# A change to a kernel

A Trainium2 kernel in raw Bass for eight cores. Each change is traced through the code before it is run; then its result is given, and at the end why.

## The inputs

From the reference program:

~~~python
kernel_name = 'mk_decoder_postln_d2_seqx_r4_b2f7f0'
~~~

The reference program's inputs, by name, type and shape, before any split over the cores:

~~~text
x: float32 [2, 1024, 256]
ctx_1024: float32 [2, 77, 256]
fside_1x16xSxS2_0: float32 [1, 16, 1024, 77]
mask_Bx1xSxS2_ik1: int32 [2, 1, 1024, 77]
L0_attn_gamma_h: float32 [256]
L0_attn_wq_h: float32 [256, 512]
L0_attn_wkv_h: float32 [256, 1024]
L0_attn_wo_h: float32 [512, 256]
L0_attn_ln_g: float32 [256]
L0_attn_ln_b: float32 [256]
L0_attn_wqkv_l: float32 [256, 1536]
L0_attn_wo_l: float32 [512, 256]
L0_attn_rt_q: float32 [256]
L0_attn_rt_kv: float32 [256]
L0_xattn_Wq: float32 [256, 256]
L0_xattn_bq: float32 [256]
L0_xattn_Wk: float32 [256, 256]
L0_xattn_bk: float32 [256]
L0_xattn_Wv: float32 [256, 256]
L0_xattn_bv: float32 [256]
L0_xattn_Wo: float32 [256, 256]
L0_ffn_fast_b: float32 [16, 16]
L0_ffn_w_fc: float32 [1024, 256]
L0_ffn_w_proj: float32 [256, 1024]
L0_ffn_u: float32 [1024, 16]
L0_ffn_v: float32 [16, 256]
L0_ffn_gate: float32 []
L1_attn_qkv_w: float32 [768, 256]
L1_attn_temperature: float32 [16, 1, 1]
L1_attn_proj_w: float32 [256, 256]
L1_attn_proj_b: float32 [256]
L1_xattn_w_out: float32 [256, 256]
L1_ffn_v_first: float32 [4, 512, 256]
L1_ffn_capital_shares: float32 [3]
L1_ffn_ln1_w: float32 [256]
L1_ffn_ln1_b: float32 [256]
L1_ffn_ln2_w: float32 [256]
L1_ffn_ln2_b: float32 [256]
L1_ffn_Wr: float32 [256, 256]
L1_ffn_Wv: float32 [256, 256]
L1_ffn_Wo: float32 [256, 256]
L1_ffn_Ws: float32 [256, 256]
L1_ffn_K_rwkv: float32 [2, 256, 1024]
L1_ffn_V_rwkv: float32 [2, 1024, 256]
L1_ffn_conf_rwkv: float32 [2, 256]
L1_ffn_W1: float32 [256, 256]
L1_ffn_W2: float32 [256, 256]
L1_ffn_W3: float32 [256, 256]
L1_ffn_conf_trans: float32 [256]
L1_ffn_w_diff: float32 [256]
L1_ffn_W_aff: float32 [256, 3]
L1_ffn_W_bridge: float32 [256, 256]
~~~

## The kernel

This version passes the check below. Parts that the changes do not touch are left out, as marked.

~~~python
from contextlib import ExitStack
import concourse.bass as bass
from concourse import mybir
F32 = mybir.dt.float32
FR = mybir.dt.float32r
BF16 = mybir.dt.bfloat16
I32 = mybir.dt.int32
ALU = mybir.AluOpType
ACT = mybir.ActivationFunctionType
AXX = mybir.AxisListType.X
P = 128
B, N, D = 2, 1024, 256
T = N // P
U = T // 2
DC = D // P
NC = 512
NH = N // NC
# ... lines 18 to 21 left out
PAD = 64
# ... lines 23 to 26 left out
KEYS = 256
H, DK = 16, 16
WIN = 64
S2 = 77
HG = 4
# ... lines 32 to 37 stand in the diff
WD = WP // 2
LEAD = 3
# ... lines 40 to 47 stand in the diff
FIRST_CONSTS = 4
MASK_CONSTS = 6
# ... lines 50 to 53 left out
        self.name, self.banks, self.full, self.free = name, banks, full, free
    def bank(self, k):
        return self.banks[k % len(self.banks)]
def decoder(nc, a, out):
    ctx = ExitStack()
    with ctx:
        def sb(name, cols, dt=F32, parts=P):
            return ctx.enter_context(nc.sbuf_tensor(name, [parts] + list(cols), dt))
        def sem(name):
            return ctx.enter_context(nc.semaphore(name))
        X = sb("X", [T, D])
# ... lines 65 to 67 left out
        XT = sb("XT", [2, DC, NP], FR)
        XO = sb("XO", [TO, D])
# ... lines 70 to 73 left out
        sc2 = sb("sc2", [D])
# ... lines 75 to 78 left out
        ident = sb("ident", [P])
        identb = sb("identb", [P], BF16)
        ones = sb("ones", [P])
# ... lines 82 to 87 left out
        cols = sb("cols", [32])
# ... lines 89 to 114 left out
        def overlay(name, off, cols):
            with ExitStack() as space:
                if off:
                    space.enter_context(nc.sbuf_tensor(f"before_{name}", [P, off], F32))
                return space.enter_context(nc.sbuf_tensor(name, [P] + list(cols), FR))
        XS = overlay("XS", 0, [2, T, D])
        OH = overlay("OH", 4096, [4, 2, NSEL])
        oTH = overlay("oTH", 13312, [PAIRS, N])
        oTL = XT[:].rearrange("p i c n -> p (i c n)")[:, P:P + PAIRS * N].rearrange("p (m n) -> p m n", m=PAIRS)
        woP = overlay("woP", 8192, [2, PAIRS, D])
# ... lines 125 to 134 stand in the diff
        def r(off, *dims, parts=P):
            n = 1
            for d in dims:
                n *= d
            v = R[0:parts, off:off + n]
            if len(dims) == 2:
                return v.rearrange("p (a b) -> p a b", a=dims[0])
            if len(dims) == 3:
                return v.rearrange("p (a b c) -> p a b c", a=dims[0], b=dims[1])
            if len(dims) == 4:
                return v.rearrange("p (a b c d) -> p a b c d", a=dims[0], b=dims[1], c=dims[2])
            return v
# ... lines 147 to 167 left out
        def pair_heads(k):
            return (k // 4) % DC, SILU_PAIRS[k % 4]
# ... lines 170 to 181 stand in the diff
        atR = r(31744, 3, 2, NC, parts=S2)
        atN = XN[0:S2].rearrange("p t d -> p (t d)")[:, 0:2 * NC].rearrange("p (e n) -> p e n", e=2)
        hr = r(26624, 4, NC)
        sqf = r(28672, 2, NC)
        Y = r(29696, 2, D)
        KT = R[:, 0:8192].bitcast(BF16).rearrange("p (h n) -> p h n", h=H)
        QT = R[:, 8192:8192 + H * NO // 2].bitcast(BF16).rearrange("p (h n) -> p h n", h=H)
# ... lines 189 to 198 left out
        wqkv1 = r(31232, DC, 3 * D)
# ... lines 200 to 217 left out
        PS = ctx.enter_context(nc.psum_tensor("PS", [P, 8, 512], F32))
# ... lines 219 to 221 left out
        A = ring("act_bank", [bk[i] for i in (0, 1, 2, 3)])
        V = ring("dve_bank", [bk[i] for i in (4, 5, 6, 7)])
        SR = ring("score_bank", [PS[:, i:i + 2, :] for i in (4, 6)])
        TR = ring("probT_bank", [bk[i] for i in (1, 2)])
# ... lines 226 to 240 left out
        xt_ready = sem("xt_ready")
        xth_ready = sem("xth_ready")
# ... lines 243 to 249 stand in the diff
        kb_ready = sem("kb_ready")
        kb_split = sem("kb_split")
        abs_sum = sem("abs_sum")
        wqkv_high = sem("wqkv_high")
        wqkv_split = sem("wqkv_split")
# ... lines 255 to 264 stand in the diff
        rstd_ready = sem("rstd_ready")
        xn_ready = sem("xn_ready")
# ... lines 267 to 293 left out
        dve_step = sem("dve_step")
# ... lines 295 to 297 left out
        marks = {}
# ... lines 299 to 305 left out
        ld_fc, ld_proj = sem("ld_fc"), sem("ld_proj")
        ss_ready = sem("ss_ready")
        block = ctx.enter_context(nc.Block())
        class Eng:
            def __init__(self, e):
                self.e, self.n, self.k = e, {}, 0
            def step(self):
                self.k += 1
                return 1
            def steps(self):
                return self.k
            def job(self, q):
                return self.n.get(q.name, 0)
            def bank(self, q):
                return q.bank(self.job(q) - 1)
            def take(self, q):
                self.n[q.name] = self.job(q) + 1
                return self.job(q)
            def claim(self, q):
                self.n[q.name] = self.job(q) + 1
                return self.job(q) > len(q.banks)
            def space(self, q):
                return self.job(q) - len(q.banks)
            def total(self, q, k=None):
                return self.job(q) if k is None else k
        def part(i, w, s, step=1, n=1):
# ... lines 332 to 338 left out
        def _(pe):
            mm = pe.matmul
# ... lines 341 to 343 left out
            def accumulate(dst, pairs, first=True, last=True):
                for i, (lhsT, rhs) in enumerate(pairs):
                    ins = mm(dst, lhsT, rhs, start=(first and i == 0), stop=(last and i == len(pairs) - 1))
                return ins
# ... lines 348 to 375 left out
            def xh(i, c, n):
                return XT[:, i, c, PAD + NC * n:PAD + NC * n + NC]
            def project(w, rhs):
                return [pair for c in range(DC) for pair in split3(lambda i: w(i, c), lambda i: rhs(i, c))]
            def mark(name, q):
                marks.setdefault(name, []).append(g.job(q))
# ... lines 382 to 426 left out
            for t in range(T):
# ... lines 428 to 439 left out
                for h in range(2):
                    ins = pe.transpose(s[:, 256 * h + P * (t % 2):256 * h + P * (t % 2) + P],
                                       OH[:, t % 4, 0, P * h:P * h + P].bitcast(F32), ident[:])
# ... lines 443 to 448 stand in the diff
                if g.claim(A):
                    pe.wait_ge(A.free, g.space(A))
                s = g.bank(A)
                accumulate(s[:, 0:NSEL], [(wq_h[:, c, P * m:P * m + P], xsel[:, 0, c]) for c in range(DC)])
                accumulate(s[:, NSEL:512], [(wkv_h[:, c, P * m:P * m + P], xsel[:, 1, c]) for c in range(DC)]).then_inc(A.full, 1)
            for h in range(2):
# ... lines 455 to 457 left out
                accumulate(s, [(xsel[:, 1, c, P * h:P * h + P], wkv_h[:, c, 512:1024]) for c in range(DC)]).then_inc(V.full, 1)
# ... lines 459 to 462 left out
            def scores(k):
                i = k // 2
                if g.claim(SR):
                    pe.wait_ge(SR.free, g.space(SR))
                s = g.bank(SR).rearrange("p e (j k) -> p e j k", j=2)
                for j in range(2):
                    p = 2 * (k % 2) + j
                    if i >= T:
                        for e in range(2):
                            rows = slice(DH * e, DH * e + DH)
                            ins = mm(s[:, e, j], hqT[rows, p, P * (i - T):P * (i - T) + P], hk(p)[rows], start=True, stop=True)
                        continue
                    for w in range(2):
                        q = P * i + WIN * w
                        lo = WIN if (i, w) == (0, 0) else WIN * w
                        hi = KEYS - WIN if (i, w) == (T - 1, 1) else WIN * w + 3 * WIN
                        for e in range(2):
                            rows = slice(DH * e, DH * e + DH)
# ... lines 481 to 516 left out
            def project_context():
# ... lines 518 to 525 left out
                accumulate(s[0:S2, 256:512], [(ctxT[:, c], xw[:, 2, c]) for c in range(DC)]).then_inc(V.full, 1)
# ... lines 527 to 543 left out
            for h in range(2):
                ins = accumulate(s[:, D * h:D * h + D], [(hqT[:, p, P * h:P * h + P], wo_h[:, p]) for p in range(PAIRS)])
            ins.then_inc(A.full, 1)
            mark("ho", A)
# ... lines 548 to 569 stand in the diff
                    pe.wait_ge(V.free, g.space(V))
                s = g.bank(V)
                for j in range(2):
                    t = 2 * u + j
                    accumulate(s[:, D * j:D * j + D],
                               [pair for p in range(PAIRS) for pair in split3(
                                   lambda i: (oTH, oTL)[i][:, p, P * t:P * t + P], lambda i: woP[:, i, p])], last=False)
                    if t == 0:
                        pe.wait_ge(A.free, g.total(A, marks["ho"][0]))
                    ins = accumulate(s[:, D * j:D * j + D],
                                     [(OHT[:, h, P * t:P * t + P], hoP[:, i, h]) for h in range(2) for i in range(2)], first=False)
# ... lines 581 to 598 stand in the diff
                for m in range(DC):
                    if n == 0 and m == DC - 1:
                        turn(2, X)
                        turn(3, X)
                    if g.claim(V):
                        pe.wait_ge(V.free, g.space(V))
# ... lines 605 to 610 stand in the diff
            def silu_scores(k):
                n = k // (4 * DC)
                m, heads = pair_heads(k)
                banks = []
                for _ in heads:
# ... lines 616 to 618 left out
                for i, (w, q) in enumerate(((0, qH), (0, qL), (1, qH))):
                    for s, j in zip(banks, heads):
                        rows = slice(32 * (j // 2), 32 * (j // 2) + 32)
# ... lines 622 to 645 left out
            for u in range(U):
                if u == U - 1:
                    turn(0, X)
# ... lines 649 to 651 left out
                for j in range(2):
                    t = 2 * u + j
# ... lines 654 to 662 stand in the diff
                        turn(3, X)
# ... lines 664 to 670 stand in the diff
                if u == U - 1:
                    turn(0, X)
# ... lines 673 to 675 left out
                pe.wait_ge(sq_ready, (HT * (u // 2 + 1)))
# ... lines 677 to 886 left out
        def _(sp):
            g = Eng(sp)
            for u in range(U):
                sp.dma_start(X[:, 2 * u:2 * u + 2], a["x"][256 * u:256 * u + 256, :].rearrange("(t p) d -> p t d", p=P)).then_inc(ld_x[u], 16)
            for dst, src in (
                (cols[:, 12:13], a["gate"].partition_broadcast(P)),
                (bvb[:], a["bv"].partition_broadcast(S2)),
# ... lines 894 to 898 left out
                (xw[:, 1], a["Wk0"].rearrange("(c p) n -> p c n", p=P)),
                (xw[:, 2], a["Wv0"].rearrange("(c p) n -> p c n", p=P)),
# ... lines 901 to 915 stand in the diff
                sp.dma_start(projp[32 * (h % HG):32 * (h % HG) + DK, h // HG], a["projT"][DK * h:DK * h + DK, :]).then_inc(ld_w1, 16)
            sp.dma_start(projp[DK:DK + 1, 0], a["proj_b"]).then_inc(ld_w1, 16)
            sp.wait_ge(V.full, g.total(V, marks["self"][0]))
            sp.dma_start(w_out, a["w_out"].rearrange("(c p) n -> p c n", p=P)).then_inc(ld_wout, 16)
            for t in range(TO):
                sp.dma_start(biasb[:, t], a["fside"][:, P * t:P * t + P, :].rearrange("h q k -> q h k")).then_inc(ld_bias[t], 16)
            for w in EXPERT:
                sp.dma_start(w7[:, EXPERT.index(w)], a[w].rearrange("(c p) n -> p c n", p=P)).then_inc(ld_w7, 16)
            for x in range(2):
                sp.dma_start(Krw[:, x], a["K_rwkv"][x].rearrange("(c p) n -> p c n", p=P)).then_inc(ld_exp, 16)
                sp.dma_start(Vrw[:, x], a["V_rwkv"][x].rearrange("(c p) n -> p c n", p=P)).then_inc(ld_exp, 16)
            sp.wait_ge(xn_ready, 4 * U + 5)
            sp.dma_start(out.rearrange("(t p) d -> p t d", p=P), XO[:]).then_inc(st_out, 16)
            sp.wait_ge(st_out, 16)
        @block.gpsimd
        def _(pool):
            steps = [0]
            def seq(ins):
                steps[0] += 1
                ins.then_inc(const_ready, 1)
                pool.wait_ge(const_ready, steps[0])
# ... lines 937 to 984 left out
            pool.tensor_tensor(XS[:, 1], xs, XS[:, 0].bitcast(F32), ALU.subtract).then_inc(xs_split, 1)
            pool.wait_ge(A.full, g.total(A, marks["srow"][1]))
            pool.memset(kT[:, :, 0:PAD], 0.0).then_inc(kpad_zero, 1)
            pool.memset(kT[:, :, PAD + N:NP], 0.0).then_inc(kpad_zero, 1)
            pool.wait_ge(ld_once, 16 * ONCE)
            pool.tensor_copy(xw0[:, 0], xw[:, 0]).then_inc(w_step, 1)
            pool.wait_ge(w_step, 1)
            pool.tensor_tensor(xw0[:, 1], xw[:, 0], xw0[:, 0].bitcast(F32), ALU.subtract).then_inc(xw0_split, 1)
            for k in range(WD):
                pool.wait_ge(rs_ready, (k + 1))
                i, h = k // 2, 4 * (k % 2)
                pool.tensor_tensor(E[:, i % 2, h:h + 4], E[:, i % 2, h:h + 4],
                                         rs[:, i % 2, h:h + 4].unsqueeze(2).to_broadcast([P, 4, KEYS]), ALU.mult).then_inc(e_norm, 1)
                if k == 2:
                    pool.wait_ge(ld_wheavy, 64)
                    pool.wait_ge(V.full, g.total(V, marks["hv"][0]))
# ... lines 1001 to 1003 left out
                if 4 <= k < 6:
                    for p in (2 * k - 8, 2 * k - 7):
                        pool.wait_ge(wo_high, p + 1)
                        pool.tensor_tensor(woP[:, 1, p], wo_l[:, p], woP[:, 0, p].bitcast(F32), ALU.subtract).then_inc(wo_split, 1)
                if k % 2 == 1 and 0 <= k // 2 - 1 < T:
# ... lines 1009 to 1015 stand in the diff
            for u in range(U):
                rstd_unit()
# ... lines 1018 to 1043 stand in the diff
                rstd_unit()
            for i in range(T + 1):
                cols_i = slice(i, i + 1) if i < T else slice(T, T + TO)
# ... lines 1047 to 1050 left out
                if i >= 1:
                    pool.wait_ge(mid_ready, i)
                    k = (i - 1) % 2
                    pool.tensor_tensor(part(k, 1, 5), heads(r1, k), part(k, 1, 3), ALU.subtract).then_inc(qs_ready, 1)
# ... lines 1055 to 1057 left out
            for k in range(2 * TO):
                t, half = k // 2, slice(8 * (k % 2), 8 * (k % 2) + 8)
                pool.wait_ge(mx_ready, k + 1)
                pool.tensor_tensor(SC[:, t, half], SC[:, t, half], mx[:, t, half].unsqueeze(2).to_broadcast([P, 8, S2]), ALU.subtract).then_inc(sc_shift, 1)
# ... lines 1062 to 1064 left out
            pool.tensor_tensor(XO[:], XO[:], XP, ALU.add).then_inc(x2_ready, 1)
# ... lines 1066 to 1068 left out
        def _(act):
# ... lines 1070 to 1087 left out
            def evac_scaled(u):
# ... lines 1089 to 1092 left out
                for plain in (True, False):
                    for c in range(DC):
                        dst = xy[:, u % 2, c] if plain else XT[:, 0, c, PAD + 256 * u:PAD + 256 * u + 256]
                        ins = act.activation(dst, s[:, c], ACT.Identity, scale=cols[:, c:c + 1], bias=cols[:, 2 + c:3 + c])
                ins.then_inc(A.free, 1)
            def evac_T(u):
                k = turned[0]
                turned[0] += 1
                job = marks["turn"][U + k]
# ... lines 1102 to 1120 left out
            for n in range(NH):
                for m in range(PAIRS):
                    act.wait_ge(A.full, g.take(A))
                    act.activation(qT[:, m, NC * n:NC * n + NC], g.bank(A), ACT.Copy, scale=DH ** -0.5).then_inc(A.free, 1)
                for m in range(PAIRS):
                    act.wait_ge(A.full, g.take(A))
                    act.activation(kT[:, m, PAD + NC * n:PAD + NC * n + NC], g.bank(A), ACT.Copy).then_inc(A.free, 1)
                if n == 0:
                    act.wait_ge(rn0_ready, 1)
                    for t in range(T):
                        act.activation(XS[:, 0, t], X[:, t], ACT.Copy, scale=rn0[:, t:t + 1]).then_inc(xs_high, 1)
            act.wait_ge(V.free, 1)
            for t in range(T + 1):
                act.wait_ge(V.full, t + 2)
                act.activation(V1[:, t], V.bank(t + 1), ACT.Copy).then_inc(V.free, 1)
            act.wait_ge(V.full, g.total(V, marks["v1"][0]))
# ... lines 1137 to 1140 left out
            for u in range(U):
                act.wait_ge(A.full, g.take(A))
# ... lines 1143 to 1148 stand in the diff
                act.activation(hqT[:, m], s[:, 0:NSEL], ACT.Copy, scale=DH ** -0.5)
                act.activation(hk(m), s[:, NSEL:2 * NSEL], ACT.Copy).then_inc(A.free, 1)
            def window_exp(k):
                i, h = k // 2, 4 * (k % 2)
                if i >= 2:
                    act.wait_ge(TR.full, g.total(TR, PAIRS * (i - 2) + 2 * (k % 2) + 2))
                act.wait_ge(SR.full, g.take(SR))
                s = g.bank(SR).rearrange("p e (j k) -> p e j k", j=2)
# ... lines 1157 to 1162 left out
                ins.then_inc(SR.free, 1)
            def window_out(i):
                g.take(OR)
                act.wait_ge(pt_used, PAIRS * (i + 1))
                s = g.bank(OR).rearrange("p (m q) -> p m q", m=PAIRS)
                if i < T:
# ... lines 1169 to 1171 left out
                    act.activation(oTH[:, :, P * i:P * i + P], s, ACT.Copy).then_inc(OR.free, 1)
                else:
                    act.activation(hqT[:, :, P * (i - T):P * (i - T) + P], s, ACT.Copy).then_inc(OR.free, 1)
# ... lines 1175 to 1177 left out
                if k >= 2 and k % 2 == 0:
                    window_out(k // 2 - 1)
# ... lines 1180 to 1199 stand in the diff
                        evac_T(2)
                        evac_T(3)
                    job = marks["q"][DC * n + m]
# ... lines 1203 to 1219 stand in the diff
                        evac_T(3)
                    act.wait_ge(A.full, g.take(A))
# ... lines 1222 to 1228 stand in the diff
                evac_T(u)
            def squares(t):
                act.wait_ge(V.full, g.total(V, marks["qk"][t]))
                s = V.bank(marks["qk"][t] - 1)
# ... lines 1233 to 1237 left out
            def split_evac(i):
                for hh in range(2):
                    act.wait_ge(A.full, g.take(A))
                    s = g.bank(A).bitcast(BF16).rearrange("p (h n) -> p h n", h=8)
                    if i < T:
                        dst = KT[0:ROWS, 8 * hh:8 * hh + 8, P * i:P * i + P]
                    else:
                        dst = QT[0:ROWS, 8 * hh:8 * hh + 8, P * (i - T):P * (i - T) + P]
                    act.activation(dst, s[0:ROWS], ACT.Copy).then_inc(A.free, 1)
# ... lines 1247 to 1282 left out
        def _(dve):
            tt, ts, stt = dve.tensor_tensor, dve.tensor_scalar, dve.scalar_tensor_tensor
            g = Eng(dve)
            def done(ins):
                ins.then_inc(dve_step, g.step())
                dve.wait_ge(dve_step, g.steps())
# ... lines 1289 to 1329 left out
            def norm_all(dst, q=None, loaded=False, before=None, after=None, scale=None):
                for u in range(U):
                    if loaded:
                        dve.wait_ge(ld_x[u], 16)
                    if before:
                        before(u)
                    if q is not None and u == U - 1:
                        split_T(0)
                    stats(u, q, scale=scale)
                    if q is not None and u == U - 1:
                        split_T(1)
                    if u >= 1:
                        normalise(u - 1, dst)
                normalise(U - 1, dst)
                if after:
                    after()
                if q is not None:
                    split_T(2)
                    split_T(3)
# ... lines 1349 to 1366 left out
            dve.memset(cnt[:], 0.0).then_inc(dve_step, g.step())
# ... lines 1368 to 1370 left out
            dve.wait_ge(dve_step, g.steps())
            for k in range(2):
                for t in range(T):
                    me = scol[:, k, t:t + 1]
                    for i, (lo, hi, op) in enumerate(((0, P * t, ALU.is_gt), (P * t, N, ALU.is_ge))):
                        if hi > lo:
                            ts(scrap(hi - lo), Srow[:, k, lo:hi], me, 0.0, op, ALU.add,
                                       accum_out=cnt[:, k, t, i:i + 1]).then_inc(dve_step, g.step())
                    stt(scrap(P), Srow[:, k, P * t:P * t + P], me, upto[:], ALU.is_equal, ALU.mult,
                        accum_out=cnt[:, k, t, 2:3]).then_inc(dve_step, g.step())
            dve.wait_ge(dve_step, g.steps())
            dve.tensor_reduce(rank[:], cnt[:], AXX, ALU.add).then_inc(dve_step, g.step())
            for t in range(T + 1):
                g.take(V)
            dve.wait_ge(dve_step, g.steps())
            dve.wait_ge(const_ready, CONSTS)
            for t in range(T):
                if t >= 4:
                    dve.wait_ge(A.full, g.total(A, marks["oh"][t // 2 - 2]))
# ... lines 1390 to 1400 stand in the diff
            def window_max(k):
                i, h = k // 2, 4 * (k % 2)
                dve.wait_ge(SR.full, g.total(SR, k + 1))
                s = SR.bank(k).rearrange("p e (j k) -> p j e k", j=2)
                dve.tensor_reduce(nm[:, i % 2, h:h + 4].rearrange("p (j e) -> p j e", j=2), s, AXX, ALU.max,
                                  negate=True).then_inc(nm_ready, 1)
            def window_sum(k):
                i, h = k // 2, 4 * (k % 2)
                dve.wait_ge(SR.free, g.total(SR, k + 1))
                dve.reciprocal(rs[:, i % 2, h:h + 4], sm[:, i % 2, h:h + 4]).then_inc(rs_ready, 1)
            for k in range(-LEAD, WD):
                if k + LEAD < WD:
                    window_max(k + LEAD)
                if 0 <= k:
                    for j in (2 * k, 2 * k + 1):
                        if j >= 3:
                            dve.wait_ge(pt_used, j - 2)
                        dve.wait_ge(TR.full, g.take(TR))
                        dve.tensor_copy(PT[:, j % 3].rearrange("p a q -> p (a q)"), g.bank(TR)).then_inc(TR.free, 1)
# ... lines 1420 to 1427 left out
            for m in range(DC):
                ins = stt(kblk0[:, m], s[:, P * m:P * m + S2].unsqueeze(1).to_broadcast([P, 8, S2]), cols[:, 8 + m:9 + m],
                    headm[:].unsqueeze(2).to_broadcast([P, 8, S2]), ALU.add, ALU.mult)
            ins.then_inc(kb_ready, 1)
            v = s[0:S2, 256:512].rearrange("p (i e d) -> p i e d", e=2, d=DK)
            bv = bvb[:].rearrange("p (i e d) -> p i e d", e=2, d=DK)
            vp = vpad0[:].rearrange("p (i e) c -> p i e c", e=2)
            for e in range(2):
                ins = tt(vp[:, :, e, DK * e:DK * e + DK], v[:, :, e], bv[:, :, e], ALU.add)
            ins.then_inc(V.free, 1)
# ... lines 1438 to 1480 stand in the diff
            ts(maskN, maskI, 0.0, None, ALU.not_equal).then_inc(mask_ready, 1)
            dve.wait_ge(mask_ready, 1)
            def heads_out(i):
                n, m = i // DC, i % DC
                dve.wait_ge(V.full, g.take(V))
                dve.tensor_copy(oTx[:, m, NC * n:NC * n + NC], g.bank(V)).then_inc(V.free, 1)
            for k in range(SILU_UNITS):
# ... lines 1488 to 1499 stand in the diff
                tt(sqf[:, k % 2], hr[:, k % 4], hr[:, k % 4], ALU.mult).then_inc(dve_step, g.step())
                dve.wait_ge(dve_step, g.steps())
                dve.wait_ge(sqh_ready, k + 1)
                tt(SQ[:, n, 1, m], sqf[:, k % 2], SQ[:, n, 0, m].bitcast(F32), ALU.subtract).then_inc(sq_ready, 1)
            norm_all(X, V, scale=sc2)
            for u in range(U):
                own_rows, rows = XO[:].rearrange("p t d -> p (t d)"), X[:, 2 * u:2 * u + 2].rearrange("p t d -> p (t d)")
                if u == 0:
                    ins = ts(own_rows, rows, quarter[:, 0:1], None, ALU.mult)
                else:
                    ins = stt(own_rows, rows, quarter[:, u:u + 1], own_rows, ALU.mult, ALU.add)
                if u < U - 1:
                    ins.then_inc(dve_step, g.step())
                    dve.wait_ge(dve_step, g.steps())
# ... lines 1514 to 1518 left out
            ins.then_inc(dve_step, g.step())
# ... lines 1520 to 1601 left out
            def shares():
# ... lines 1603 to 1609 left out
                def step(ins):
                    ins.then_inc(dve_step, g.step())
                    dve.wait_ge(dve_step, g.steps())
# ... lines 1613 to 1696 left out
~~~

## The check

Each version is built for the chip and then run in the instruction-level simulator with its race detector on. The run must end, and the outputs must be finite and agree with the reference within bounds. A version can fail by a data race, a semaphore race, a deadlock, NaN or inf, wrong values, a read of memory that it has not written, or a refusal by the build. The simulator fills memory that was never written with NaN and refuses most reads of bytes that still belong to an earlier tile.

## Change 1, to the kernel above

~~~diff
--- before.py
+++ after.py
@@ -32,6 +32,7 @@
 HID = 1024
 HT = HID // P
 RANK = 16
+LRK = 96
 COMB = 6
 ROWS = COMB * DK + 1
 WP = PAIRS * (T + 2)
@@ -40,8 +41,6 @@
 SILU_PAIRS = ((0, 2), (4, 6), (1, 3), (5, 7))
 SILU_UNITS = NH * DC * 4
 AT_SLOTS = 4
-COMPARE_AFTER = (3, 5)
-HIGH_AFTER = 13
 EXPERT = ("Wr", "Wv", "Wo", "Ws", "W1", "W2", "W3")
 NEG = -1.0e30
 EPS = 1.0e-5
@@ -125,10 +124,14 @@
         hoP = overlay("hoP", 32256, [2, 2, D])
         qH = overlay("qH", 13312, [DC, N])
         qL = overlay("qL", 6144, [DC, N])
-        kbP = overlay("kbP", 23552, [2, DC, 8, S2])
+        kbP = overlay("kbP", 0, [2, DC, 8, S2])
         wqkvP = overlay("wqkvP", 7168, [2, DC, 3 * 512])
-        W1P = overlay("W1P", 17408, [2, DC, HID])
-        W2P = overlay("W2P", 21504, [HT, D])
+        W2P = overlay("W2P", 22016, [HT, D])
+        W1P = overlay("W1P", 24064, [DC, HID])
+        uW = overlay("uW", 18944, [HT, LRK])
+        uS = overlay("uS", 19712, [HID])
+        zW = overlay("zW", 20736, [2, DC, LRK])
+        zS = overlay("zS", 16384, [N])
         SQ = overlay("SQ", 0, [NH, 2, HT, NC])
         wkv1P = overlay("wkv1P", 24576, [2, DC, 2 * D])
         R = sb("R", [34816])
@@ -170,12 +173,12 @@
         def hk(p):
             return r(5632 + KEYS * p, KEYS)
         xy = r(33792, 2, DC, 256)
-        W1T, W2T = r(0, DC, HID), r(2048, HT, D)
-        absW1, absW2 = r(17408, DC, HID), r(27648, HT, D)
-        sum1, sum2 = r(19456, HID), r(20480, D)
-        above1, above2, lowrank = r(27648, DC, HID), r(17408, HT, D), r(29696, DC, HID)
-        sc1, hi1, lo1, hi2, lo2 = r(10240, HID), r(11264, HID), r(12288, HID), r(20736, D), r(20992, D)
-        lr_v, lr_p, lr_fb, lr_u = r(26016, D, parts=RANK), r(26272, D, parts=RANK), r(26528, RANK, parts=RANK), r(26624, HID, parts=RANK)
+        W2T, W1T = r(22016, HT, D), r(24064, DC, HID)
+        sum1, sum2, sc1 = r(12288, HID), r(33280, D), r(12288, HID)
+        above1, above2 = r(0, HID), r(26624, HT // 2, D)
+        lr_v, lr_fb, lr_u = r(17408, D, parts=RANK), r(17664, RANK, parts=RANK), r(17920, HID, parts=RANK)
+        lr_us, lr_z = r(21120, HT, RANK), r(21248, DC, RANK)
+        sc1c, inv1c = r(21280, HT), r(21288, HT)
         maskI = R[0:S2, 4096:5120].bitcast(I32)
         maskN = r(5120, N, parts=S2)
         oTx = r(15360, DC, N)
@@ -243,7 +246,6 @@
         ot_low = sem("ot_low")
         mid_ready = sem("mid_ready")
         wo_high = sem("wo_high")
-        w1_high = sem("w1_high")
         wo_split = sem("wo_split")
         hoh_ready = sem("hoh_ready")
         qh_ready = sem("qh_ready")
@@ -255,10 +257,12 @@
         xw0_split = sem("xw0_split")
         pt_used = sem("pt_used")
         ld_low = sem("ld_low")
-        abs_ready = sem("abs_ready")
-        cmp_ready = sem("cmp_ready")
+        ternary_ready = sem("ternary_ready")
         w_step = sem("w_step")
-        ffn_w_ready = sem("ffn_w_ready")
+        lr_zero = sem("lr_zero")
+        lr_ready = sem("lr_ready")
+        us_ready = sem("us_ready")
+        z_high = sem("z_high")
         wkv1_split = sem("wkv1_split")
         sqh_ready = sem("sqh_ready")
         ve_ready = sem("ve_ready")
@@ -443,6 +447,12 @@
                 if t % 2 == 1:
                     ins.then_inc(A.full, 1)
                     mark("oh", A)
+            pe.wait_ge(abs_sum, 2)
+            for rhs in (sum1[:, 0:NC], sum1[:, NC:HID], sum2):
+                if g.claim(A):
+                    pe.wait_ge(A.free, g.space(A))
+                mm(g.bank(A)[:, 0:rhs.shape[1]], ones[:], rhs, start=True, stop=True).then_inc(A.full, 1)
+                mark("scale", A)
             pe.wait_ge(V.free, g.total(V))
             pe.wait_ge(ld_wheavy, 64)
             for m in range(PAIRS):
@@ -548,22 +558,6 @@
             pe.wait_ge(ot_low, T)
             pe.wait_ge(wo_split, PAIRS)
             for u in range(U):
-                if u == 2:
-                    pe.wait_ge(abs_sum, 1)
-                    for n in range(NH):
-                        if g.claim(V):
-                            pe.wait_ge(V.free, g.space(V))
-                        mm(g.bank(V), ones[:], sum1[:, NC * n:NC * n + NC], start=True, stop=True).then_inc(V.full, 1)
-                    pe.wait_ge(ld_low, 48)
-                    if g.claim(V):
-                        pe.wait_ge(V.free, g.space(V))
-                    mm(g.bank(V)[0:RANK, 0:D], lr_fb, lr_v, start=True, stop=True).then_inc(V.full, 1)
-                    mark("lr", V)
-                if u == 3:
-                    pe.wait_ge(abs_sum, 2)
-                    if g.claim(V):
-                        pe.wait_ge(V.free, g.space(V))
-                    mm(g.bank(V)[:, 0:D], ones[:], sum2, start=True, stop=True).then_inc(V.full, 1)
                 if u == U - 1:
                     turn(0, X)
                 if g.claim(V):
@@ -581,18 +575,17 @@
                 ins.then_inc(V.full, 1)
             mark("l0", V)
             turn(1, X)
-            pe.wait_ge(V.free, g.total(V, marks["lr"][0]))
+            pe.wait_ge(ld_low, 48)
+            if g.claim(A):
+                pe.wait_ge(A.free, g.space(A))
+            s = g.bank(A)
+            for m in range(HT):
+                pe.transpose(s[:, m:m + 1], sc1[0:1, P * m:P * m + P], ident[0:1, 0:1])
+                pe.transpose(s[:, RANK * (m + 1):RANK * (m + 2)], lr_u[:, P * m:P * m + P], ident[0:RANK, 0:RANK])
             for c in range(DC):
-                for n in range(NH):
-                    if g.claim(A):
-                        pe.wait_ge(A.free, g.space(A))
-                    ins = mm(g.bank(A), lr_p[:, P * c:P * c + P], lr_u[:, NC * n:NC * n + NC], start=True, stop=True)
-                    if (c, n) == (DC - 1, NH - 1):
-                        g.claim(A)
-                        ins.then_inc(A.full, 2)
-                    else:
-                        ins.then_inc(A.full, 1)
-            mark("lowrank", A)
+                ins = mm(s[:, 160 + RANK * c:160 + RANK * (c + 1)], lr_v[:, P * c:P * c + P], lr_fb, start=True, stop=True)
+            ins.then_inc(A.full, 1)
+            mark("lr", A)
             pe.wait_ge(xw0_split, 1)
             for n in range(NH):
                 await_turned()
@@ -605,6 +598,18 @@
                     s = g.bank(V)
                     accumulate(s, project(lambda i, c: xw0[:, i, c, P * m:P * m + P], lambda i, c: xh(i, c, n))).then_inc(V.full, 1)
                     mark("q", V)
+            pe.wait_ge(us_ready, 1)
+            for i in range(2):
+                if g.claim(A):
+                    pe.wait_ge(A.free, g.space(A))
+                s = g.bank(A)
+                for j in range(4):
+                    ins = pe.transpose(s[0:LRK, P * j:P * j + P], uW[:, 4 * i + j].bitcast(F32), ident[:])
+                if i == 0:
+                    ins.then_inc(A.full, 1)
+                else:
+                    g.claim(A)
+                    ins.then_inc(A.full, 2)
             pe.wait_ge(kb_split, 1)
             slot = [None]
             mark("silu", A)
@@ -654,9 +659,13 @@
                     ins = accumulate(s[:, D * j:D * j + D], [(oTx[:, c, P * t:P * t + P], xw[:, 3, c]) for c in range(DC)])
                 ins.then_inc(V.full, 1)
             turn(1, X)
-            pe.wait_ge(ffn_w_ready, 2)
+            pe.wait_ge(ternary_ready, 4)
             for n in range(NH):
                 await_turned()
+                if g.claim(V):
+                    pe.wait_ge(V.free, g.space(V))
+                accumulate(g.bank(V)[0:LRK], project(lambda i, c: zW[:, i, c], lambda i, c: xh(i, c, n))).then_inc(V.full, 1)
+                mark("z", V)
                 for m in range(HT):
                     if n == 0 and m == 2:
                         turn(2, X)
@@ -664,7 +673,10 @@
                     if g.claim(A):
                         pe.wait_ge(A.free, g.space(A))
                     s = g.bank(A)
-                    accumulate(s, project(lambda i, c: W1P[:, i, c, P * m:P * m + P], lambda i, c: xh(i, c, n))).then_inc(A.full, 1)
+                    accumulate(s, [(W1P[:, c, P * m:P * m + P], xh(i, c, n)) for c in range(DC) for i in range(2)], last=False)
+                    if m == 0:
+                        pe.wait_ge(V.free, g.total(V, marks["z"][n]))
+                    mm(s, uS[0:LRK, P * m:P * m + P], zS[0:LRK, NC * n:NC * n + NC], start=False, stop=True).then_inc(A.full, 1)
                     mark("relu", A)
             own_turned = []
             for u in range(U):
@@ -901,15 +913,14 @@
                 (xw[:, 3], a["Wo0"].rearrange("(c p) n -> p c n", p=P)),
             ):
                 sp.dma_start(dst, src).then_inc(ld_once, 16)
-            sp.wait_ge(pt_used, WP)
             sp.dma_start(W1T, a["w_fcT"].rearrange("(c p) n -> p c n", p=P)).then_inc(ld_fc, 16)
             sp.dma_start(W2T, a["w_projT"].rearrange("(c p) n -> p c n", p=P)).then_inc(ld_proj, 16)
+            sp.wait_ge(SR.full, 2 * T)
             for dst, src in ((lr_v, a["v"]), (lr_u, a["uT"]), (lr_fb, a["fbT"])):
                 sp.dma_start(dst, src).then_inc(ld_low, 16)
             sp.wait_ge(V.full, g.total(V, marks["l0"][0]))
             sp.dma_start(maskI, a["maskT"]).then_inc(ld_mask, 16)
             sp.wait_ge(V.full, g.total(V, marks["xout"][0]))
-            sp.wait_ge(ffn_w_ready, 2)
             sp.dma_start(wqkv1, a["qkv1T"].rearrange("(c p) n -> p c n", p=P)).then_inc(ld_wqkv1, 16)
             sp.wait_ge(projp_zero, 1)
             for h in range(H):
@@ -1009,7 +1020,11 @@
                     i = k // 2 - 1
                     pool.wait_ge(OR.free, i + 1)
                     pool.tensor_tensor(oTL[:, :, P * i:P * i + P], oTs, oTH[:, :, P * i:P * i + P].bitcast(F32), ALU.subtract).then_inc(ot_low, 1)
+            pool.wait_ge(SR.full, 2 * T)
+            pool.memset(uW[:].bitcast(F32), 0.0).then_inc(lr_zero, 1)
+            pool.memset(zW[:].bitcast(F32), 0.0).then_inc(lr_zero, 1)
             pool.wait_ge(kb_ready, 1)
+            pool.wait_ge(TR.full, g.total(TR, WP))
             pool.tensor_copy(kbP[:, 0], kblk0[:]).then_inc(w_step, 1)
             pool.wait_ge(w_step, 2)
             pool.tensor_tensor(kbP[:, 1], kblk0[:], kbP[:, 0].bitcast(F32), ALU.subtract).then_inc(kb_split, 1)
@@ -1018,26 +1033,14 @@
             def next_w(ins, n):
                 ins.then_inc(w_step, 1)
                 pool.wait_ge(w_step, n)
-            def wide1(v):
-                return v.unsqueeze(1).to_broadcast([P, DC, HID])
-            pool.wait_ge(cmp_ready, 1)
-            next_w(pool.tensor_tensor(above1, above1, W1T, ALU.subtract), 3)
-            next_w(pool.tensor_tensor(above1, above1, wide1(sc1), ALU.mult), 4)
-            pool.wait_ge(cmp_ready, 2)
-            pool.tensor_tensor(W2P[:], above2, W2T, ALU.subtract).then_inc(ffn_w_ready, 1)
-            pool.wait_ge(ffn_w_ready, 1)
-            pool.wait_ge(A.free, g.total(A, marks["lowrank"][0]))
-            next_w(pool.tensor_tensor(above1, above1, lowrank, ALU.add), 5)
-            pool.wait_ge(w1_high, 1)
-            pool.tensor_tensor(W1P[:, 1], above1, W1P[:, 0].bitcast(F32), ALU.subtract).then_inc(ffn_w_ready, 1)
             for u in range(U):
                 rstd_unit()
             pool.wait_ge(V.full, g.total(V, marks["xout"][0]))
             pool.memset(projp, 0.0).then_inc(projp_zero, 1)
             pool.wait_ge(ld_wqkv1, 16)
-            next_w(pool.tensor_copy(wkv1P[:, 0], wqkv1[:, :, D:3 * D]), 6)
+            pool.wait_ge(A.full, g.total(A, marks["relu"][-1]))
+            next_w(pool.tensor_copy(wkv1P[:, 0], wqkv1[:, :, D:3 * D]), 3)
             pool.tensor_tensor(wkv1P[:, 1], wqkv1[:, :, D:3 * D], wkv1P[:, 0].bitcast(F32), ALU.subtract).then_inc(wkv1_split, 2)
-            pool.wait_ge(A.full, g.total(A, marks["relu"][-1]))
             pool.memset(V32[:, :, :, DK + 1:32], 0.0).then_inc(v_zero, 1)
             pool.memset(V32[:, :, :, DK:DK + 1], 1.0).then_inc(v_zero, 1)
             for u in range(U):
@@ -1143,6 +1146,9 @@
                 s = g.bank(A)
                 act.activation(OHT[:, :, 256 * u:256 * u + 256], s.rearrange("p (h n) -> p h n", h=2),
                                ACT.Copy).then_inc(A.free, 1)
+            for _ in range(3):
+                g.take(A)
+            act.wait_ge(A.free, g.total(A))
             for m in range(PAIRS):
                 act.wait_ge(A.full, g.take(A))
                 s = g.bank(A)
@@ -1180,20 +1186,9 @@
             act.wait_ge(A.full, g.take(A))
             s = g.bank(A)
             act.activation(hoP[:, 0], s.rearrange("p (s d) -> p s d", s=2), ACT.Copy).then_inc(hoh_ready, 1)
-            act.wait_ge(ld_fc, 16)
-            act.activation(absW1, W1T, ACT.Abs).then_inc(abs_ready, 1)
-            act.wait_ge(ld_proj, 16)
-            act.activation(absW2, W2T, ACT.Abs).then_inc(abs_ready, 1)
             evac_T(0)
             evac_T(1)
-            for c in range(DC):
-                for n in range(NH):
-                    act.wait_ge(A.full, g.take(A))
-                    s = g.bank(A)
-                    last = (c, n) == (DC - 1, NH - 1)
-                    if last:
-                        g.take(A)
-                    act.activation(lowrank[:, c, NC * n:NC * n + NC], s, ACT.Copy).then_inc(A.free, 2 if last else 1)
+            g.take(A)
             for n in range(NH):
                 for m in range(DC):
                     if n == 0 and m == DC - 1:
@@ -1203,17 +1198,21 @@
                     act.wait_ge(V.full, job)
                     act.activation(qH[:, m, NC * n:NC * n + NC], V.bank(job - 1), ACT.Identity,
                                    bias=cols[:, 6 + m:7 + m]).then_inc(qh_ready, 1)
+            for i in range(2):
+                act.wait_ge(A.full, g.take(A))
+                act.activation(uS[0:LRK, 4 * P * i:4 * P * i + 4 * P], g.bank(A)[0:LRK], ACT.Copy).then_inc(A.free, i + 1)
+            g.take(A)
             for k in range(SILU_UNITS):
                 g.take(A)
                 act.wait_ge(A.full, g.take(A))
                 b = (g.job(A) - 2) % len(A.banks)
                 act.activation(at(k), PS[0:S2, b:b + 2, :], ACT.Silu, scale=DK ** -0.5).then_inc(A.free, 2)
-                if k == HIGH_AFTER:
-                    act.wait_ge(w_step, 5)
-                    act.activation(W1P[:, 0], above1, ACT.Copy).then_inc(w1_high, 1)
             evac_T(0)
             evac_T(1)
             for n in range(NH):
+                job = marks["z"][n]
+                act.wait_ge(V.full, job)
+                act.activation(zS[0:LRK, NC * n:NC * n + NC], V.bank(job - 1)[0:LRK], ACT.Copy).then_inc(z_high, 1)
                 for m in range(HT):
                     if n == 0 and m == 2:
                         evac_T(2)
@@ -1222,7 +1221,7 @@
                     k = HT * n + m
                     if k >= 4:
                         act.wait_ge(sq_ready, k - 3)
-                    act.activation(hr[:, k % 4], g.bank(A), ACT.Relu).then_inc(A.free, 1)
+                    act.activation(hr[:, k % 4], g.bank(A), ACT.Relu, scale=sc1c[:, m:m + 1]).then_inc(A.free, 1)
                     act.wait_ge(A.free, g.total(A))
                     act.activation(SQ[:, n, 0, m], hr[:, k % 4], ACT.Square).then_inc(sqh_ready, 1)
             for u in range(U):
@@ -1390,11 +1389,33 @@
                 for k in range(2):
                     ins = ts(OH[:, t % 4, k], iota[:], rank[:, k, t:t + 1], None, ALU.is_equal)
                 ins.then_inc(oh_ready, 1)
+                if t == 3:
+                    dve.wait_ge(ld_fc, 16)
+                    dve.wait_ge(ld_proj, 16)
+                    dve.wait_ge(V.full, g.total(V))
+                    dve.tensor_reduce(sum1, W1T.rearrange("p c n -> p n c"), AXX, ALU.add, apply_absolute_value=True).then_inc(abs_sum, 1)
+                    dve.tensor_reduce(sum2, W2T.rearrange("p k d -> p d k"), AXX, ALU.add, apply_absolute_value=True).then_inc(abs_sum, 1)
             for k in range(2):
                 for c in range(DC):
                     dve.wait_ge(V.full, g.take(V))
                     ts(xsel[:, k, c], g.bank(V)[:, 0:NSEL], cols[:, 4 + c:5 + c], float(D) ** 0.5, ALU.mult,
                        ALU.mult).then_inc(V.free, 1)
+            def ternary(dst, w, scale, above):
+                done(stt(above, scale, 0.5, w, ALU.mult, ALU.is_lt))
+                done(stt(w, scale, -0.5, w, ALU.mult, ALU.is_gt))
+                tt(dst, above, w, ALU.subtract).then_inc(ternary_ready, 1)
+            for i, job in enumerate(marks["scale"]):
+                dve.wait_ge(A.full, g.total(A, job))
+                dve.wait_ge(A.free, g.total(A, job - 1))
+                if i < NH:
+                    ts(sc1[:, NC * i:NC * i + NC], A.bank(job - 1), 1.0 / D, 1e-5, ALU.mult, ALU.max).then_inc(A.free, 1)
+                else:
+                    ts(sc2[:], A.bank(job - 1)[:, 0:D], 1.0 / HID, 1e-5, ALU.mult, ALU.max).then_inc(A.free, 1)
+            dve.wait_ge(A.free, g.total(A, marks["scale"][-1]))
+            for c in range(DC):
+                if c:
+                    dve.wait_ge(ternary_ready, c)
+                ternary(W1P[:, c], W1T[:, c], sc1, above1)
             for h in range(2):
                 dve.wait_ge(V.full, g.take(V))
                 dve.tensor_copy(hv[:, h], g.bank(V)).then_inc(V.free, 1)
@@ -1438,43 +1459,44 @@
             dve.wait_ge(hoh_ready, 1)
             s = A.bank(marks["ho"][0] - 1).rearrange("p (s d) -> p s d", s=2)
             tt(hoP[:, 1], s, hoP[:, 0].bitcast(F32), ALU.subtract).then_inc(A.free, 1)
-            dve.wait_ge(abs_ready, 1)
-            tt(sum1, absW1[:, 0], absW1[:, 1], ALU.add).then_inc(abs_sum, 1)
-            dve.wait_ge(abs_ready, 2)
-            dve.tensor_reduce(sum2, absW2.rearrange("p k d -> p d k"), AXX, ALU.add).then_inc(abs_sum, 1)
-            def halves(lo, hi, scale):
-                ts(hi, scale, 0.5, None, ALU.mult)
-                ts(lo, scale, -0.5, None, ALU.mult).then_inc(dve_step, g.step())
-                dve.wait_ge(dve_step, g.steps())
-            def scales(u):
-                if u == 2:
-                    for n in range(NH):
-                        dve.wait_ge(V.full, g.take(V))
-                        ts(sc1[:, NC * n:NC * n + NC], g.bank(V), 1.0 / D, 1e-5, ALU.mult, ALU.max).then_inc(V.free, 1)
-                    dve.wait_ge(V.full, g.take(V))
-                    ts(lr_p, g.bank(V)[0:RANK, 0:D], cols[0:RANK, 12:13], None, ALU.mult).then_inc(V.free, 1)
-                if u == 3:
-                    dve.wait_ge(V.full, g.take(V))
-                    ts(sc2[:], g.bank(V)[:, 0:D], 1.0 / HID, 1e-5, ALU.mult, ALU.max).then_inc(V.free, 1)
+            for h in range(2):
+                if h:
+                    dve.wait_ge(ternary_ready, 2 + h)
+                rows = slice(HT // 2 * h, HT // 2 * h + HT // 2)
+                ternary(W2P[:, rows], W2T[:, rows], sc2[:].unsqueeze(1).to_broadcast([P, HT // 2, D]), above2)
+            def low_rank():
+                job = marks["lr"][0]
+                dve.wait_ge(lr_zero, 2)
+                dve.wait_ge(A.full, g.total(A, job))
+                s = A.bank(job - 1)
+                done(dve.tensor_copy(sc1c, s[:, 0:HT]))
+                done(dve.reciprocal(inv1c, sc1c))
+                done(tt(lr_us, s[:, RANK:RANK * (HT + 1)].rearrange("p (m k) -> p m k", m=HT),
+                        inv1c.unsqueeze(2).to_broadcast([P, HT, RANK]), ALU.mult))
+                done(ts(lr_z, s[:, 160:160 + DC * RANK].rearrange("p (c k) -> p c k", c=DC), cols[:, 12:13], None, ALU.mult))
+                high = uW[:, :, 0:64].rearrange("p m (b k) -> p m b k", b=2)[:, :, :, 0:RANK]
+                done(dve.tensor_copy(high, lr_us.unsqueeze(2).to_broadcast([P, HT, 2, RANK])))
+                tt(uW[:, :, 64:64 + RANK], lr_us, uW[:, :, 0:RANK].bitcast(F32), ALU.subtract).then_inc(us_ready, 1)
+                zv = [zW[:, i].rearrange("p c (b k) -> p c b k", b=3)[:, :, :, 0:RANK] for i in range(2)]
+                z = lr_z.unsqueeze(2).to_broadcast([P, DC, 3, RANK])
+                dve.tensor_copy(zv[0], z).then_inc(A.free, 1)
+                dve.wait_ge(A.free, g.total(A, job))
+                tt(zv[1], z, zv[0].bitcast(F32), ALU.subtract).then_inc(lr_ready, 1)
+            def z_low(n):
+                dve.wait_ge(V.full, g.take(V))
+                dve.wait_ge(z_high, n + 1)
+                cut = slice(NC * n, NC * n + NC)
+                tt(zS[32:32 + RANK, cut], g.bank(V)[32:32 + RANK], zS[32:32 + RANK, cut].bitcast(F32), ALU.subtract).then_inc(V.free, 1)
             def low_query(n, m):
                 g.take(V)
                 dve.wait_ge(qh_ready, DC * n + m + 1)
                 cut = slice(NC * n, NC * n + NC)
                 stt(qL[:, m, cut], g.bank(V), cols[:, 6 + m:7 + m], qH[:, m, cut].bitcast(F32), ALU.add, ALU.subtract).then_inc(V.free, 1)
-            def compare(i):
-                w, above, hi, lo = ((W1T, above1, hi1, lo1), (W2T, above2, hi2, lo2))[i // 2]
-                rows = DC if i < 2 else HT
-                if i % 2 == 0:
-                    halves(lo, hi, (sc1, sc2[:])[i // 2])
-                    tt(above, w, hi.unsqueeze(1).to_broadcast([P, rows, hi.shape[1]]), ALU.is_gt)
-                else:
-                    tt(w, w, lo.unsqueeze(1).to_broadcast([P, rows, lo.shape[1]]), ALU.is_lt).then_inc(cmp_ready, 1)
             def between_turns():
-                compare(0)
+                low_rank()
                 low_query(0, 0)
-            norm_all(X, V, before=scales, after=between_turns)
+            norm_all(X, V, after=between_turns)
             low_query(0, 1)
-            compare(1)
             for m in range(DC):
                 low_query(1, m)
             dve.wait_ge(ld_mask, 16)
@@ -1488,12 +1510,11 @@
                 n = k // (4 * DC)
                 dve.wait_ge(A.free, g.total(A, marks["silu"][0] + 2 * (k + 1)))
                 tt(at(k), at(k), maskN[:, NC * n:NC * n + NC].unsqueeze(1).to_broadcast([S2, 2, NC]), ALU.mult).then_inc(masked, 1)
-                if k in COMPARE_AFTER:
-                    compare(2 + COMPARE_AFTER.index(k))
                 if k % 4 == 2 and k > 4:
                     heads_out(k // 4 - 1)
             heads_out(NH * DC - 1)
-            norm_all(X, V)
+            norm_all(X, V, after=lambda: z_low(0))
+            z_low(1)
             for k in range(NH * HT):
                 n, m = k // HT, k % HT
                 dve.wait_ge(A.free, g.total(A, marks["relu"][k]))
~~~

### Trace

1. Hunks in order.
 - Constants: `LRK = 96` added; `COMPARE_AFTER` and `HIGH_AFTER` dropped.
 - Overlays: `kbP` moves to 0, `W2P`/`W1P` to 22016/24064; `uW`, `uS`, `zW`, `zS` are new. `W2T`/`W1T` take the same bytes as `W2P`/`W1P`; scratch and `lr_*` move.
 - Semaphores: `abs_ready`, `cmp_ready`, `w1_high`, `ffn_w_ready` go; `ternary_ready`, `lr_zero`, `lr_ready`, `us_ready`, `z_high` arrive.
 - PE: three scale matmuls on ring A; the old scale and lowrank matmuls go; one `lr` bank; `uW` transposes; `z` on ring V; W1 uses one ternary weight plus a `uS`/`zS` matmul.
 - SP: weights load without the `pt_used` wait; `lr_*` wait for `SR.full` 16; wqkv1 loses a wait.
 - Pool: memsets of `uW`/`zW`; a `TR.full` wait before `kbP`; the W1/W2 arithmetic goes; `wkv1P` waits for the last relu matmul.
 - ACT: takes for the scale jobs; abs, lowrank and W1 high copies go; `uS` and `zS` copies; Relu gains a scale.
 - DVE: abs sums, `ternary`, `low_rank`, `z_low`.

2. Layout sizes in 4-byte columns. `W2T` is 8·256 = 2048: 22016 to 24064. `W1T` is 2·1024: 24064 to 26112. `uW` 768: 18944 to 19712. `uS` to 20736. `zW` 384: to 21120. `lr_us` to 21248, `lr_z` to 21280, `sc1c` and `inv1c` to 21296. `zS` 16384 to 17408 starts where `SQ` (16384 long) ends. The new names do not overlap each other except in the intended in-place pairs. Whether `qT`, `kT` or `projp` lie in these ranges is decided by left-out lines; no finding rests on that.

3. Can `sum1` (12288 to 13312) overwrite `wqkvP` (7168 to 13312) while it is read? At t = 3 DVE does `dve.wait_ge(V.full, g.total(V))`, which includes the nine V1 jobs taken just before. The Trainium skill states that matmuls complete in program order, so the earlier q and k projections are also finished if they precede V1, as ACT's evacuation order indicates. Closed on what is printed.

4. Scale jobs on A: are the frees ordered? DVE waits `A.free >= job - 1` before each increment, and ACT takes three jobs and waits for `A.free` at the total. One order of increments remains. `sc1` overwrites `sum1` half by half, each half after its own matmul's `A.full`.

5. `ternary`: `(0.5*scale) < w` goes to `above`, `(-0.5*scale) > w` goes to `w` in place, then the difference is taken. Each step passes `done`. For c = 1 the wait `ternary_ready >= 1` protects `above1`; W2 waits for 3 before reusing `above2`. The count reaches 4, which is what PE awaits. Consistent.

6. Does the silu pair stay aligned? Ring A formerly received 4 + 1 lowrank jobs here; now it gets 3 + 1 + 2 + 1 = 7. Both are odd, so `b = (job - 2) % 4` keeps its parity. The last `uW` job increments full by 2 and ACT frees `i + 1` = 1, then 2, matching the extra claim.

7. Low-rank algebra: the bank holds `lr_v.T @ lr_fb` at 160 + 16c, so z = h·vᵀ·fbT·gate, and `uS` holds u divided by the scale. Relu's `scale=sc1c[:, m:m+1]` restores the scale. Rows 0, 32, 64 of `zS` carry high, low, high; `uS` carries high, high, low. Values would agree, with padding zeroed by the memsets that raise `lr_zero`.

8. `kbP` at 0: Pool waits `TR.full >= 40` and `kb_ready` first. `w_step` runs 1, 2, then 3 at `wkv1P`, with no missing number. `wkv1P` (24576 to 26624) overlaps `W1P` but now follows `marks["relu"][-1]`.

9. Now the FFN, where z was placed across three engines. Question: can `z_low(1)` run where DVE calls it?
 DVE order: `norm_all(X, V, after=lambda: z_low(0))`, then `z_low(1)`, then `for k in range(NH * HT)`, whose `tt(SQ[:, n, 1, m], ...)` does `.then_inc(sq_ready, 1)`.
 ACT order for n = 0: the zS copy makes `z_high` 1; then m = 0..7. For n = 1 the second zS copy makes `z_high` 2.

10. First trips. PE issues z(0); ACT copies it; DVE `z_low(0)` waits `z_high >= 1`, subtracts, frees V. PE proceeds past `pe.wait_ge(V.free, g.total(V, marks["z"][n]))`. ACT runs k = 0 and 1, then `evac_T(2)`, `evac_T(3)` at m = 2; DVE's `split_T(2)` and `split_T(3)` follow. ACT runs k = 2 and 3. With four A banks freed, PE can issue m = 4..7 and then z(1). V.full therefore reaches what `z_low(1)` wants; PE is not the obstacle.

11. k = 4 on ACT: `if k >= 4: act.wait_ge(sq_ready, k - 3)` needs `sq_ready >= 1`. The only increment in the printed lines is in DVE's k loop, behind `z_low(1)`. The total of 16 fits PE's waits for `HT * (u // 2 + 1)` = 8 and 16, so no additional increment is implied.
 DVE in `z_low(1)`: `dve.wait_ge(z_high, n + 1)` needs `z_high >= 2`. Its second increment is on ACT at n = 1, behind k = 4..7.

12. So ACT waits for DVE's first `sq_ready`, and DVE waits for ACT's second `z_high`. Could ACT reach n = 1 past the wait? Its queue is in order, and eight relus stand between with only four `hr` slots exempt from the wait. Could DVE reach k = 0? `z_low(1)` is an unconditional call before the loop. The cycle does not depend on timing: PE then stops at `V.free` for z(1).

13. Remaining places, briefly: `z_low` operands all start at partition 32; PE's transposes of `sc1[0:1]` and `lr_u` produce [128, 1] and [128, 16], which fit. None of these would stop the run before the cycle.

14. Weighing: the unseen neighbours of the early weight load are only a possible race, while the ACT and DVE cycle at k = 4 follows from printed lines on every schedule. The forecast is a deadlock in the FFN of the first layer.

Verdict before the run: it deadlocks (chance of passing: 3 in 100).

### Result

The version deadlocked.

~~~text
DeadlockException: Deadlock detected!
simulate(): machine quiescent with 45 timeline(s) still parked — deadlock:
  core 0 I-1567: parked on SemWait { wait: SyncWait { sync_type: semaphore, id: 101, ant_name: Some("act_bank_free"), wait_mode: sem_ge_imm, wait_value: Some(77), wait_reg: None }, receive_overhead_ns: 29 }
  core 0 I-1588: parked on D
~~~

## Trying a fix

Steps 11 and 12 found it. The cut message's `act_bank_free` wait for 77 on core 0 is likely PE claiming A for relu k = 8, behind ACT's stop. `z_low(1)` must run after DVE's k = 7 and before k = 8.

~~~diff
--- before.py
+++ after.py
@@ -1515,6 +1515,7 @@
             heads_out(NH * DC - 1)
             norm_all(X, V, after=lambda: z_low(0))
-            z_low(1)
             for k in range(NH * HT):
+                if k == HT:
+                    z_low(1)
                 n, m = k // HT, k % HT
                 dve.wait_ge(A.free, g.total(A, marks["relu"][k]))
~~~

DVE now gives `sq_ready` 8 before `z_low(1)`; ACT needs only 4 of them to finish k = 7 and raise `z_high` to 2. PE receives z(1)'s `V.free` before relu k = 8, and the order of V takes is unchanged because the loop takes none in between. The main risk is a race that the deadlock hid, around the early weight load or reused columns whose neighbours are left out. Chance of passing: 84 in 100.

The patched version passed the check.

The pass confirms that ending Vector's early call lets the run finish without a reported race; the patched version was not run on a chip. It cures the wait cycle and gives up no part of the change. The try's "must run after DVE's k = 7" is too strict: Activation's k = 7 needs `sq_ready` 4, so `z_low(1)` could run any time after DVE's k = 3 and before its k = 8. The forecast's "before relu k = 8" holds for Activation's unit, but not for all of PE's work on it: `accumulate(..., last=False)` comes before PE's `V.free` wait, which holds only the `uS`/`zS` matmul at m = 0 and what follows it. Naming relu k = 8 leaned on left-out A jobs.

## Why change 1 failed

The rule that decides the case comes from the code's waits: two in-order queues may not each wait for a count that the other raises only later in its own order. Before the change neither queue had a z step. Vector went from `norm_all(X, V)` straight into its k loop, so `sq_ready` could rise while Activation ran its Relu units. The Trainium skill states that ScalarE and VectorE queues are strict FIFO, so a chip would hang too (not run).

The trace in hindsight. The forecast was right, by the real cause; steps 9 to 12 decided it. The printed part of the message shows only a wait on `act_bank_free`; the waits of Activation and Vector are read from the code, and the patch that passed moves only the call that closes their cycle.

Step 12 has a false detail: "PE then stops at `V.free` for z(1)". Four Relu units are freed, so PE can issue m = 4 to 7 of n = 0 and then z(1). At m = 0 of n = 1, `pe.wait_ge(A.free, g.space(A))` precedes the V wait, so PE stops on A.

Step 5 says that each step of `ternary` passes `done`; only the two comparisons do, and the final difference increments `ternary_ready` instead, which does not change its conclusion. Step 3 leaned on left-out lines for the order of the V1 jobs, and step 2 left unseen ranges open. The patched version passed, so no race was reported there.

To carry over. When a step is placed ahead of a loop on one queue, check whether any of its waits needs a producer that is held back by increments made later on that same queue.
